# A change to a kernel

A Trainium2 kernel in raw Bass for eight cores. Each change is traced through the code before it is run; then its result is given, and at the end why.

## The inputs

From the reference program:

~~~python
kernel_name = 'mk_macaron_d2_jaxref_r8_62f761'
~~~

The reference program's inputs, by name, type and shape, before any split over the cores:

~~~text
L0_attn_x: float32 [4, 512, 128]
L0_attn_qkv_w: float32 [3072, 128]
L0_attn_out_w: float32 [128, 1024]
L0_attn_bias_p: float32 [16, 1, 1]
L0_attn_bias_a: float32 [16, 1, 1]
L0_attn_rope_freqs: float32 [32]
L0_ffn_gate_w: float32 [32, 128]
L0_ffn_gate_b: float32 [32]
L0_ffn_w1: float32 [32, 129, 512]
L0_ffn_w2: float32 [32, 513, 128]
L1_attn_Wq: float32 [128, 128]
L1_attn_Wk: float32 [128, 128]
L1_attn_Wv: float32 [128, 128]
L1_attn_Wo: float32 [128, 128]
L1_ffn_w_gate: float32 [352, 128]
L1_ffn_w_up: float32 [352, 128]
L1_ffn_w_down: float32 [128, 352]
~~~

## The kernel

This version passes the check below. Parts that the changes do not touch are left out, as marked.

~~~python
import math
from contextlib import ExitStack
import numpy as np
import concourse.bass as bass
from concourse import mybir
F32 = mybir.dt.float32
I32 = mybir.dt.int32
F32R = mybir.dt.float32r
ALU = mybir.AluOpType
ACT = mybir.ActivationFunctionType
AX = mybir.AxisListType
NCORES = 8
P = 128
B, S, D = 4, 512, 128
TB = S // P
TO = TB // 2
# ... lines 17 to 20 left out
NJ = 4
NR = E // NJ
NC1 = H1 // P
# ... lines 24 to 29 left out
NU = 8
# ... lines 31 to 37 left out
        self.e, self.sem, self.n = e, sem, 0
# ... lines 39 to 42 left out
def build(nc, a, out):
    ctx = ExitStack()
    with ctx:
        def sb(name, shape, dt=F32):
            return ctx.enter_context(nc.sbuf_tensor(name, shape, dt))
        def sem(name):
            return ctx.enter_context(nc.semaphore(name))
# ... lines 50 to 52 left out
        xo = sb("xo", [P, TO, D])
        xTo = sb("xTo", [P, SO])
        cst = sb("cst", [P, 80])
        gwT, mine, acol, pcol = cst[:, 0:E], cst[:, 32:34], cst[:, 34:50], cst[:, 50:66]
# ... lines 57 to 67 left out
        mTm = sb("mTm", [P, NJ, NR * NR])
        hTm = sb("hTm", [P, NC1, NJ, NR * NR])
        o_sb = sb("o_sb", [P, D])
        gat = sb("gat", [P, 4, S])
        prob, rest, hsb, expl = gat[:, 0, :], gat[:, 1, :], gat[:, 1, :], gat[:, 2, :]
# ... lines 73 to 85 left out
        st = sb("st", [P, TB, 6])
# ... lines 87 to 94 left out
        rsum = sb("rsum", [P, 2, NU])
        nmax = sb("nmax", [P, 4])
        sums = sb("sums", [P, 4])
        PS = ctx.enter_context(nc.psum_tensor("PS", [P, 8, 512], F32))
# ... lines 99 to 104 left out
        W2 = own(phase2, "W2", [P, E * NC1 * D])
        w2_sb = W2[:, :].rearrange("p (e c d) -> p e c d", e=E, c=NC1)
# ... lines 107 to 122 left out
        LOW = (low_bits[:, 0, :], low_bits[:, 1, :])
        COSP = (qcos[:, :], kcs[:, 0, :])
        SINP = (gat[:, 3, :], kcs[:, 1, :])
        HIGH = (scr[:, 5, :], gat[:, 1, :])
# ... lines 127 to 132 left out
        RB1 = own(phase2, "RB1", [P, TO, P])
        K4 = own(phase2, "K4", [P, 4, S], F32R)
        Q4 = own(phase2, "Q4", [P, 4, SO])
        wo1 = own(phase2, "wo1", [P, 4, D])
        wqk1 = own(phase2, "wqk1", [P, 2, 4, P])
        wv1 = own(phase2, "wv1", [P, D])
        phase2.close()
        phase1.close()
        QP1 = own(phase1, "QP1", [P, 4, 4, SO], F32R)
        SS1 = own(phase1, "SS1", [P, 3, S])
        VS1 = own(phase1, "VS1", [P, 4, 4, 4, 32])
        q_xs, q_m, q_e = (own(phase1, n, [P, 2, 2 * I4]) for n in ("q_xs", "q_m", "q_e"))
        q_sc, q_ri = (own(phase1, n, [P, 2, 2 * I4 // BLK]) for n in ("q_sc", "q_ri"))
        f_sg, f_h = (own(phase1, n, [P, 2, 2, I4]) for n in ("f_sg", "f_h"))
        f_hq = own(phase1, "f_hq", [P, 2, 2, I4P])
        f_hT = own(phase1, "f_hT", [P, 2, 2, 3, P])
        phase1.close()
        s_bar = sem("stage_ended")
        s_dve, s_pool = sem("dve_own"), sem("pool_own")
        s_ldx, s_ldc = sem("x_loaded"), sem("constants_loaded")
        s_ldd, s_ldg = sem("fp4_down_loaded"), [sem(f"fp4_{n}_loaded") for n in ("gate", "up")]
        s_ldb, s_ldq = sem("expert_biases_loaded"), sem("wqkv_loaded")
        s_ldo = sem("wo0_loaded")
        s_w1 = [sem(f"w1_experts{g}_loaded") for g in range(NR)]
        s_w2 = [sem(f"w2_experts{g}_loaded") for g in range(NR)]
        s_ld1 = sem("attn1_weights_loaded")
        s_idt, s_io, s_hmk, s_zer, s_sl1 = (sem("ident_ready"), sem("iotas_ready"), sem("head_mask_ready"), sem("masks_zeroed"),
                                            sem("sel1_ready"))
        s_d1, s_dm = sem("key_minus_query_ready"), sem("causal_tables_ready")
        s_gwz, s_gw = sem("gate_pads_zeroed"), sem("gate_ready")
        s_st, s_ln, s_std, s_xn = sem("stats_ready"), sem("variance_ready"), sem("std_ready"), sem("xn_ready")
        s_tp, s_xT = sem("xT_in_psum"), sem("xT_ready")
        s_lg, s_nm, s_ex, s_C = sem("logits_ready"), sem("logit_max_ready"), sem("logit_exp_ready"), sem("C_ready")
        s_rct, s_rcc = sem("reciprocal_rows_in_psum"), sem("reciprocal_rows_ready")
        s_lgx, s_rc, s_CT2 = sem("logits_for_exp_ready"), sem("logit_sum_reciprocals_ready"), sem("CT_second_half_ready")
        s_ctp, s_CT, s_mps, s_mT = sem("CT_in_psum"), sem("CT_ready"), sem("merged_in_psum"), sem("merged_ready")
        s_h, s_hg, s_htp, s_hT = sem("hidden_in_psum"), sem("hidden_ready"), sem("hiddenT_in_psum"), sem("hiddenT_ready")
        s_ops, s_o, s_y0 = sem("expert_out_in_psum"), sem("expert_out_ready"), sem("moe_y_in_psum")
# ... lines 171 to 174 left out
        s_q1, s_qx, s_qh = sem("h0_scaled"), sem("quantised_x_ready"), [sem(f"quantised_h{p}_ready") for p in range(2)]
        s_h1x, s_h1a = sem("h1_part_scaled"), sem("h1_part_magnitude_ready")
        s_ga, s_up, s_sg, s_hm, s_tph, s_hqT, s_dn = (sem("gate_in_psum"), sem("up_in_psum"), sem("silu_ready"), sem("h_ready"), sem("hqT_in_psum"),
                                                sem("hqT_ready"), sem("down_in_psum"))
        s_eps, s_wo1z, s_xTo = sem("eps_ready"), sem("wo1_zeroed"), sem("own_xT_ready")
        s_fin, s_out = sem("out_tiles_ready"), sem("out_stored")
        block = ctx.enter_context(nc.Block())
        def end_stage(e):
            e.drain().then_inc(s_bar, 1)
        def wait_stage(e, k):
            at(e, s_bar, 5 * k)
        def barrier(e, k):
            end_stage(e)
            wait_stage(e, k)
        XN_BEFORE = (0, 4, 8, 12, 16, 20)
# ... lines 190 to 199 stand in the diff
            last.then_inc(s_ln, 1)
            e.wait_ge(s_std, l + 1)
            ch(e.reciprocal(rstd[:, 0:tiles], std[:, 0:tiles]))
        def ln_apply(e, src, tiles):
            for t in tiles:
                e.tensor_scalar(xn[:, t, :], src[:, t, :], mv[:, t, 0:1], rstd[:, t:t + 1], ALU.subtract, ALU.mult).then_inc(s_xn, 1)
        def ln_table(e, l):
            e.activation(warm[:, l:l + 1], eps[:, 0:1], ACT.Sqrt)
        def ln_act(e, l, tiles):
            e.wait_ge(s_ln, l + 1)
            e.activation(std[:, 0:tiles], mv[:, 0:tiles, 1], ACT.Sqrt, bias=eps[:, 0:1]).then_inc(s_std, 1)
            e.activation(warm[:, 6 + l:7 + l], eps[:, 0:1], ACT.Silu if l in (3, 5) else ACT.Exp)
            wait_stage(e, l)
        def keep_warm(e, bank, count):
            for _ in range(count):
                e.matmul(PS[:, bank, 0:P], ident[:, :], ident[:, :], start=True, stop=True)
        def xt_pe(e, l, k):
            for t in range(TB):
                e.wait_ge(s_xn, XN_BEFORE[l] + t + 1)
                last = e.transpose(PS[:, t // 2, t % 2 * P:(t % 2 + 1) * P], xn[:, t, :], ident[:, :])
                if t % 2:
                    last.then_inc(s_tp, 1)
        def xt_act(e, k):
            for i in range(2):
                e.wait_ge(s_tp, 2 * k + i + 1)
# ... lines 225 to 230 stand in the diff
            def hidden(half, g):
                e.wait_ge(s_w1[g], 16 * (r + 1))
                for j in range(NJ):
                    last = e.matmul(PS[32 * j:32 * j + NR, H_BANK[half], 0:HALF], mTm[:, j, NR * g:NR * g + NR],
                                    w1_sb[:, NJ * g + j, HALF * half:HALF * (half + 1)], start=False, stop=(g == NR - 1),
                                    skip_group_check=True)
                if g == NR - 1:
                    last.then_inc(s_h, 1)
            def hidden_t(half):
                e.wait_ge(s_hg, 2 * r + half + 1)
                for i in range(2):
                    c = 2 * half + i
# ... lines 243 to 249 stand in the diff
                                        w2_sb[:, NJ * g + j, c, :], start=False, stop=(final and c == chunks[-1]),
                                        skip_group_check=True)
                if final:
                    last.then_inc(s_ops, 1)
            if r == 0:
                e.wait_ge(s_ldc, 16)
                e.wait_ge(s_eps, 2)
            for bank in (LOGITS, LOGITS_EXP):
                e.matmul(PS[:, bank, :], ident[:, :], gb.broadcast_to([P, S]), start=True, stop=False, skip_group_check=True)
            if r == 1:
                keep_warm(e, 2, WARM_LN)
            xt_pe(e, 2 * r, k)
            if r == 0:
                e.wait_ge(s_gw, 1)
            else:
                keep_warm(e, 2, WARM_COPY)
            for bank, done in ((LOGITS, s_lg), (LOGITS_EXP, s_lgx)):
                for i in range(2):
                    e.wait_ge(s_xT, 2 * k + i + 1)
                    last = e.matmul(PS[:, bank, 2 * P * i:2 * P * (i + 1)], gwTp[:, :], xT[:, 2 * P * i:2 * P * (i + 1)],
                                    start=False, stop=(i == 1), skip_group_check=True)
                last.then_inc(done, 1)
# ... lines 272 to 274 left out
            for half in range(2):
                e.matmul(PS[:, H_BANK[half], 0:HALF], sel1[:, :], b1p[:, HALF * half:HALF * (half + 1)], start=True, stop=False,
                         skip_group_check=True)
            e.matmul(PS[:, 3, 0:D], sel1[:, :], b2p, start=True, stop=False, skip_group_check=True)
            if r == 1:
                keep_warm(e, 2, WARM_TOP8)
            e.wait_ge(s_C, r + 1)
            for t in range(TB):
                last = e.transpose(PS[:, CT_BANK[t // 2], t % 2 * P:(t % 2 + 1) * P], prob[:, t * P:(t + 1) * P], ident[:, :])
                if t % 2:
                    last.then_inc(s_ctp, 1)
            e.wait_ge(s_rc, r + 1)
            e.transpose(PS[:, LOGITS, 0:P], rc_rows, ident[:, :]).then_inc(s_rct, 1)
            keep_warm(e, 7, WARM_COPY - 1)
            for t in range(TB):
                e.wait_ge((s_CT, s_CT2)[t // 2], r + 1)
                last = e.matmul(PS[:, 6, 0:P], xn[:, t, :], CT[:, t, :], start=(t == 0), stop=(t == TB - 1))
            last.then_inc(s_mps, 1)
            e.wait_ge(s_mT, r + 1)
            if r == 0:
                for g in range(NR):
                    for half in range(2):
                        hidden(half, g)
                for half in range(2):
                    hidden_t(half)
                e.wait_ge(s_hT, 2)
# ... lines 301 to 307 stand in the diff
                for g in range(NR):
                    if g == NR // 2:
                        hidden_t(0)
                    hidden(1, g)
                e.wait_ge(s_hT, 3)
                for g in range(NR):
                    if g == NR // 2:
                        hidden_t(1)
                    expert_out(range(0, 2), g, False)
                e.wait_ge(s_hT, 4)
                for g in range(NR):
# ... lines 319 to 327 stand in the diff
            ln_act(e, 2 * r, TB)
            xt_act(e, k)
            e.wait_ge(s_nm, r + 1)
            e.wait_ge(s_lgx, r + 1)
            e.activation(expl, PS[:, LOGITS_EXP, :], ACT.Exp, bias=col[:, 0:1], accum_out=col[:, 1:2]).then_inc(s_ex, 1)
            e.wait_ge(s_ctp, 2 * r + 1)
            e.activation(gat[:, 2, 0:2 * P], PS[:, CT_BANK[0], 0:2 * P], ACT.Copy).then_inc(s_CT, 1)
            e.wait_ge(s_rct, r + 1)
            e.activation(rc_cols, PS[:, LOGITS, 0:P], ACT.Copy).then_inc(s_rcc, 1)
            if r == 0:
                prep_act(e)
            for half in range(2):
                e.wait_ge(s_h, 2 * r + half + 1)
                e.activation(hsb[:, HALF * half:HALF * (half + 1)], PS[:, H_BANK[half], 0:HALF], ACT.Gelu).then_inc(s_hg, 1)
            if r == 0:
# ... lines 343 to 347 left out
            e.activation(o_sb[:, :], PS[:, 3, 0:D], ACT.Copy, scale=col[:, 2:3]).then_inc(s_o, 1)
# ... lines 349 to 355 left out
        def moe_dve(e, ch, r):
            ln_dve(e, ch, 2 * r, x, TB)
            wait_stage(e, 2 * r)
            if r == 0:
                e.wait_ge(s_ldc, 16)
                e.wait_ge(s_gwz, 1)
                e.tensor_copy(gwTp[:, :].rearrange("p (j b) -> p j b", j=NJ)[:, :, 0:NR],
                              gwT.rearrange("p (r j) -> p j r", j=NJ)).then_inc(s_gw, 1)
# ... lines 364 to 372 left out
            e.scalar_tensor_tensor(prob, rest, BIG, expl, ALU.is_ge, ALU.mult).then_inc(s_C, 1)
            ch(e.reciprocal(col[:, 2:3], col[:, 1:2]))
            e.tensor_scalar(rc_rows, ident[:, :], 0.0, col[:, 2:3], ALU.mult, ALU.add).then_inc(s_rc, 1)
# ... lines 376 to 383 left out
            merged, rc = (v.rearrange("p (j b) -> p j b", j=NJ)[:, :, 0:NR] for v in (PS[:, 6, 0:P], rc_cols))
            e.tensor_tensor(mTm[:, :, 0::NR + 1], merged, rc, ALU.mult).then_inc(s_mT, 1)
            def hidden_copy(half):
                e.wait_ge(s_htp, 2 * r + half + 1)
                for i in range(2):
                    last = e.tensor_copy(hTm[:, 2 * half + i, :, 0::NR + 1],
                                         PS[:, HT_BANK[half], i * P:(i + 1) * P].rearrange("p (j b) -> p j b", j=NJ)[:, :, 0:NR])
                last.then_inc(s_hT, 1)
            if r == 0:
                prep_tables(e, ch)
                hidden_copy(0)
                hidden_copy(1)
                for h in range(16):
                    table(e, h)
            else:
                e.wait_ge(s_wq, 1)
                e.wait_ge(s_ldg[1], 16)
                weight_scale(e, ch, *gate_up(1))
                weight_round(e, ch, *gate_up(1))
                hidden_copy(0)
                e.wait_ge(s_wq, 2)
                e.wait_ge(s_ldg[0], 16)
# ... lines 406 to 414 stand in the diff
            ch(e.tensor_scalar(sc, sc, 1.0 / 6.0, 1e-12, ALU.mult, ALU.max))
            ch(e.reciprocal(ri, sc))
        def quant_magic(e, ch, src, ri, xs, ex, m):
            ch(e.scalar_tensor_tensor(xs, src, 1.0 - 2.0 ** -22, ri, ALU.mult, ALU.mult))
            ch(e.tensor_scalar(ex, xs.bitcast(I32), 0x7F800000, None, ALU.bitwise_and))
            return e.tensor_scalar(m, ex.bitcast(F32), 1.0, MAGIC, ALU.max, ALU.mult)
        def bc(sc, nb):
            return sc.unsqueeze(2).broadcast_to([sc.shape[0], nb, BLK])
        def blocks(v):
            return v.rearrange("p (n k) -> p n k", k=BLK)
        def weight_operands(rows, nb):
            n = nb * BLK
            return q8_sc[0:rows, 0:nb], q8_ri[0:rows, 0:nb], q8_xs[0:rows, 0:n], q8_e[0:rows, 0:n], q8_m[0:rows, 0:n]
        def weight_scale(e, ch, w, rows, nb):
            sc, ri, xs, ex, m = weight_operands(rows, nb)
            quant_scale(e, ch, blocks(w), sc, ri)
            ch(quant_magic(e, ch, blocks(w), bc(ri, nb), blocks(xs), blocks(ex.bitcast(I32)), blocks(m)))
        def weight_round(e, ch, w, rows, nb):
            sc, ri, xs, ex, m = weight_operands(rows, nb)
            ch(e.tensor_tensor(xs, xs, m, ALU.add))
# ... lines 435 to 447 left out
        def q_operands(r, kind, p):
            nt = UT[r]
            if kind == "x":
                src = dst = blocks(xn[:, nt * p:nt * p + nt, :].rearrange("p t d -> p (t d)"))
                n = nt * D
            else:
                src = blocks(f_h[:, p, 0:nt, :].rearrange("p t i -> p (t i)"))
                dst = f_hq[:, p, 0:nt, 0:I4].rearrange("p t (n k) -> p t n k", k=BLK)
                n = nt * I4
            return src, dst, [v[:, p, 0:n] for v in (q_xs, q_e, q_m)], [v[:, p, 0:n // BLK] for v in (q_sc, q_ri)]
        def quant_round(e, ch, r, kind, p):
            src, dst, (xs, ex, mm), (sc, ri) = q_operands(r, kind, p)
            nb = sc.shape[-1]
            ch(e.tensor_tensor(xs, xs, mm, ALU.add))
# ... lines 462 to 485 left out
        def fp4_pe(e, r):
            nt = UT[r]
            def gate_up(p):
# ... lines 489 to 494 left out
                if p == 0:
                    keep_warm(e, 6, WARM_COPY - 1)
# ... lines 497 to 504 left out
            def down(p):
# ... lines 506 to 513 left out
                keep_warm(e, 1 - p, 2)
                for k in range(nt):
                    e.wait_ge(s_hqT, h_tile(r, p, k) + 1)
                    for c in range(3):
                        last = e.matmul(PS[:, 1 - p, k * D:(k + 1) * D], f_hT[:, p, k, c, :], wd[:, c, :],
                                        start=(c == 0), stop=(c == 2), skip_group_check=True)
                last.then_inc(s_dn, 1)
            keep_warm(e, 6, WARM_QUANT[r])
            for p in range(2):
                gate_up(p)
            keep_warm(e, 6, WARM_H[r])
# ... lines 525 to 545 left out
        def fp4_dve(e, ch, r, l, src_x):
            nt = UT[r]
            def scale(kind, p):
                src, dst, (xs, ex, mm), (sc, ri) = q_operands(r, kind, p)
                quant_scale(e, ch, src, sc, ri)
                return quant_magic(e, ch, src, bc(ri, sc.shape[-1]), blocks(xs), blocks(ex.bitcast(I32)), blocks(mm))
# ... lines 552 to 582 left out
            for i, (k, cols) in enumerate(h1_parts(r)):
# ... lines 584 to 587 left out
                ch(e.scalar_tensor_tensor(t, m, CLAMP, xs, ALU.max, ALU.add))
# ... lines 589 to 592 left out
            for p in range(2):
                e.wait_ge(s_dn, 2 * r + p + 1)
                xv = src_x[:, nt * p:nt * p + nt, :].rearrange("p t d -> p (t d)")
                last = e.scalar_tensor_tensor(xv, PS[:, 1 - p, 0:nt * D], 0.5, xv, ALU.mult, ALU.add)
# ... lines 597 to 603 left out
        BOTH = ("scores_in_psum", "scores_ready", "exp_ready", "recip_ready", "recip_spread", "probsT_in_psum",
# ... lines 605 to 613 left out
        def g_(w, n):
            return names[(w, n)]
        HB = (2, 4)
        NB = (8, 4)
# ... lines 618 to 633 left out
        def score_bank(w, U):
            return U % 2 if w == 0 or U < NU else (0, 1, 4)[U % 3]
        def wait_evac(e, w, U):
            if U < 0:
                return
            n, u = divmod(U, NU)
# ... lines 640 to 642 left out
            else:
                e.wait_ge(g_(w, "probsT_ready"), n * (NU - len(late)) + sum(v not in late for v in range(u + 1)))
        def evac(e, w, n, u):
            e.wait_ge(g_(w, "probsT_in_psum"), n * NU + u + 1)
# ... lines 647 to 650 left out
            src = PS[:, 2 + u % 2, 0:nk * P].rearrange("p (k m) -> p k m", k=nk)
            if u in DVE_EVAC[w]:
                e.tensor_copy(dst, src).then_inc(g_(w, "probsT_ready_dve"), 1)
            else:
                e.activation(dst, src, ACT.Copy).then_inc(g_(w, "probsT_ready"), 1)
# ... lines 656 to 664 left out
        def att_pe(e, w):
            def scores(n, u):
                U = n * NU + u
                bank = score_bank(w, U)
                if w == 1 and U == NU:
                    e.wait_ge(g_(1, "k_low"), 3)
                else:
                    at(e, g_(w, "scores_ready"), U - 1 if w == 0 or U < NU else U - 2)
# ... lines 673 to 704 left out
            def v_proj(n):
                if n >= EARLY_V:
                    e.wait_ge(g_(0, "q_rotated"), min(n + 3, NB[0]))
                for t in range(TB):
                    last = e.matmul(PS[:, v_bank(n), t * P:(t + 1) * P], xT[:, t * P:(t + 1) * P], wqkv[:, n, 2, :], start=True, stop=True,
                                    skip_group_check=True)
                last.then_inc(g_(0, "v_in_psum"), 1)
            def proj1(n, k):
                if (n, k) in ((2, 1), (3, 0)):
                    e.wait_ge(g_(1, QK[k] + "_low"), 1)
                rhs = (xTo, xT)[k]
                e.matmul(qk1_bank(n, k), wqk1[:, k, n, :], rhs[:, :], start=True, stop=True)\
                    .then_inc(g_(1, QK[k] + "_in_psum"), 1)
            def probs_t(n, u):
                U = n * NU + u
                wait_evac(e, w, U - 2)
                if w == 1 and n == 0:
                    keep_warm(e, 2 + u % 2, WARM_STEP)
                e.wait_ge(g_(w, "exp_ready"), U + 1)
# ... lines 724 to 726 left out
            def pv(n, k):
                if k == 0:
                    wait_evac(e, w, (n + 1) * NU - 1)
                    if DVE_EVAC[w]:
                        wait_evac(e, w, n * NU + DVE_EVAC[w][-1])
# ... lines 732 to 737 left out
                for h in range(HB[w]):
                    lhs = V0(n)[:, k, M * h:M * h + M] if w == 0 else VS1[:, n, k, h, :]
                    last = e.matmul(PS[M * h:M * h + M, 6, q0:q1], lhs, PT[w][n % 2][:, h, k, q0:q1],
                                    start=(k == 0), stop=(k == 3), skip_group_check=True)
# ... lines 742 to 753 left out
            def y(n):
                e.wait_ge(g_(w, "outT_ready"), n + 1)
                if (w, n) == (1, 0):
                    e.wait_ge(g_(1, "k_low"), 4)
                y_tiles(n, range(QT[w]))
            def y_tiles(n, tiles):
                rhs = wo1[:, n, :] if w == 1 else wo0[:, n, :]
                for t in tiles:
                    last = e.matmul(PS[:, 7, t * P:(t + 1) * P], OT[:, t * P:(t + 1) * P], rhs,
                                    start=(n == 0 and t == 0), stop=(n == NB[w] - 1), skip_group_check=True)
                last.then_inc(g_(w, "y_in_psum"), 1)
            N = NB[w]
            if w == 0:
                keep_warm(e, 7, 10)
                xt_pe(e, 1, 1)
                keep_warm(e, 7, WARM_COPY)
                e.wait_ge(s_ldq, 16)
                e.wait_ge(s_xT, 4)
                proj(0, 1)
                proj(0, 0)
                v_proj(0)
                proj(1, 1)
# ... lines 776 to 782 stand in the diff
                e.wait_ge(s_xT, 8)
                proj1(0, 1)
                e.wait_ge(s_xTo, 1)
# ... lines 786 to 797 stand in the diff
            if w == 0:
# ... lines 799 to 804 stand in the diff
                e.wait_ge(g_(1, "all_v_ready"), 1)
            for n in range(N):
                for u in range(NU):
                    ahead = n * NU + u + (3 if w == 1 and n * NU + u >= NU - 2 else 2)
                    while done <= min(ahead, N * NU - 1):
                        scores(done // NU, done % NU)
                        done += 1
                    if w == 0:
                        if u in (0, 2) and n + 2 < N:
                            proj(n + 2, 1 if u == 0 else 0)
                        if n == 0 and u in (1, 3):
                            v_proj(2 + u // 2)
                        if u == 7 and n >= EARLY_V:
                            v_proj(n)
                    for k in range(4):
                        if n >= 1 and u == PV_AT[k]:
                            pv(n - 1, k)
                    if n >= 1 and u == RSUMS_AT:
                        rsums(n - 1)
                    if n >= 2 and u == Y_AT:
                        y(n - 2)
                    if u >= T_LAG:
# ... lines 827 to 835 stand in the diff
                e.wait_ge(g_(w, "v_ready"), N)
                e.wait_ge(g_(w, "outT_ready"), N - 1)
                M = P // HB[w]
                nk = TB if w == 0 else KEYS[i] // P
                for k in range(nk):
                    for h in range(HB[w]):
                        lhs = V0(N - 1)[:, k, M * h:M * h + M] if w == 0 else VS1[:, N - 1, k, h, :]
                        last = e.matmul(PS[M * h:M * h + M, bank, 0:q1 - q0], lhs, PT[w][(N - 1) % 2][:, h, k, q0:q1],
                                        start=(k == 0), stop=(k == nk - 1), skip_group_check=True)
                last.then_inc(g_(w, "out_in_psum"), 1)
                if i == 0:
                    rsums(N - 1)
            for i, (q0, q1, bank) in enumerate(LAST[w]):
                e.wait_ge(g_(w, "outT_ready"), N + i)
                y_tiles(N - 1, range(q0 // P, q1 // P))
        SCALED = (2, 3)
        def scaled_buffer(w):
            return lambda U: (SS, SS1)[w][:, U % SCALED[w], :]
        def att_act(e, w):
            N = NB[w]
            scaled = scaled_buffer(w)
            def exps(n, u):
                U = n * NU + u
# ... lines 859 to 861 left out
                e.activation(PP[:, u % 4, 0:wd_], scaled(U)[:, 0:wd_], ACT.Exp, bias=nmax[:, u % 4:u % 4 + 1],
                             scale=-1.0, accum_out=sums[:, u % 4:u % 4 + 1]).then_inc(g_(w, "exp_ready"), 1)
# ... lines 864 to 879 left out
            def high(n, k):
                e.wait_ge(g_(0, QK[k] + "_ready"), n + 1)
                wait_stacked(e, k, n - 1)
                if k == 1:
                    at(e, g_(0, "scores_in_psum"), (n - 1) * NU)
# ... lines 885 to 910 left out
            for n in range(N):
                for u in range(NU):
                    exps(n, u)
                    m, v = divmod(n * NU + u - EVAC_LAG, NU)
# ... lines 915 to 920 left out
                    if w == 0:
# ... lines 922 to 925 left out
                        for m, k in {0: {0: ((1, 1),), 2: ((1, 0),), 5: ((2, 1),)}, 1: {0: ((2, 0),), 5: ((3, 1),), 7: ((3, 0),)}}\
                                .get(n, {5: ((n + 2, 1),), 7: ((n + 2, 0),)}).get(u, ()):
                            if m < N:
                                high(m, k)
            for u in range(NU - EVAC_LAG, NU):
                evac(e, w, N - 1, u)
                if w == 0 and u == NU - 2:
                    v_copy(N - 1)
            rsums(N - 1)
        SWAPPED = ((0, 1), (1, 1), (1, 0))
        def add(e, n, k):
            e.wait_ge(g_(0, QK[k] + "_rotated"), n + 1)
            e.tensor_tensor(K_FIRST if (n, k) == (0, 1) else cos_part(n, k), cos_part(n, k), sin_part(n, k),
                            ALU.subtract if (n, k) in SWAPPED else ALU.add).then_inc(g_(0, QK[k] + "_ready"), 1)
# ... lines 940 to 947 left out
        def att_dve(e, ch, w):
            N = NB[w]
            ns = SCALED[w]
            scaled = scaled_buffer(w)
            def recip(n, u):
                e.reciprocal(rsum[:, n % 2, u:u + 1], sums[:, u % 4:u % 4 + 1]).then_inc(g_(w, "recip_ready"), 1)
            def step(n, u):
                U = n * NU + u
                e.wait_ge(g_(w, "scores_in_psum"), U + 1)
                if U >= ns:
                    e.wait_ge(g_(w, "exp_ready"), U - ns + 1)
                    recip((U - ns) // NU, (U - ns) % NU)
# ... lines 960 to 969 left out
                e.tensor_tensor_reduce(scaled(U)[:, 0:wd_], PS[:, score_bank(w, U), 0:wd_], bias, scale=scale, scalar=BIG, op0=ALU.add,
                                       op1=ALU.min, accum_out=nmax[:, u % 4:u % 4 + 1]).then_inc(g_(w, "scores_ready"), 1)
            def out_t(n):
                e.wait_ge(g_(w, "out_in_psum"), n + 1)
                e.wait_ge(g_(w, "rsum_ready"), n + 1)
                at(e, g_(w, "y_in_psum"), n)
                wd_ = QT[w] * P
                e.tensor_tensor(OT[:, 0:wd_], PS[:, 6, 0:wd_], RS[:, 0:wd_], ALU.mult).then_inc(g_(w, "outT_ready"), 1)
# ... lines 978 to 1004 left out
            if w == 0:
# ... lines 1006 to 1010 left out
                add(e, 0, 0)
# ... lines 1012 to 1014 left out
            else:
# ... lines 1016 to 1019 left out
                ch(e.tensor_scalar(xo3, xt3[:, 1:3, :], mine[:, 1:2], None, ALU.mult))
                e.scalar_tensor_tensor(xo3, xt3[:, 0::3, :], mine[:, 0:1], xo3, ALU.mult, ALU.add).then_inc(s_xTo, 1)
# ... lines 1022 to 1024 left out
            for n in range(N):
                for u in range(NU):
                    step(n, u)
                    if w == 0:
                        if n == 0 and u == 0:
                            add(e, 1, 1)
                            cos_only(1, 0)
                        k_at = 3 if n == 0 else 2
                        for k, part in {k_at: ((1, 0), (1, 1), (1, 2)), 4: ((0, 0), (0, 1)), 5: ((0, 2),)}.get(u, ()):
                            if n + 2 < N:
                                rope(n + 2, k, part)
                    if w == 1:
                        split = {0: (1, 1), 1: (1, 0), 2: (2, 0), 3: (2, 1), 5: (3, 0), 6: (3, 1)}
                        if n == 0 and u in split:
                            low1(*split[u])
                        if n == 0 and u in (0, 2):
                            mask_first((2 + u // 2,))
                    m, v = divmod(n * NU + u - ns, NU)
                    if m >= 0 and v in DVE_EVAC[w]:
                        evac(e, w, m, v)
                    if u == OUT_AT and n >= 2:
                        out_t(n - 2)
# ... lines 1047 to 1064 stand in the diff
            ch(e.tensor_tensor(xv, PS[:, 7, 0:QT[w] * P], xv, ALU.add))
        def att_pool(e, ch, w):
            N = NB[w]
            def spread(n):
                e.wait_ge(g_(w, "recip_ready"), (n + 1) * NU)
                at(e, g_(w, "rsum_in_psum"), n)
                shape = [P, QT[w], HB[w], P // HB[w]]
                e.tensor_tensor(RBW[w][:, :, :].rearrange("p t (h m) -> p t h m", h=HB[w]),
                                rsum[:, n % 2, 0:NU].rearrange("p (h t) -> p t h", t=QT[w]).unsqueeze(3).broadcast_to(shape),
                                one[:, 0:1].unsqueeze(2).unsqueeze(3).broadcast_to(shape), ALU.mult).then_inc(g_(w, "recip_spread"), 1)
            def masks(n):
                e.wait_ge(g_(1, "q_low"), n + 1)
                shape = [P, 4, SO]
                e.tensor_tensor(QP1[:, n, :, :], Q4[:, n, :].unsqueeze(1).broadcast_to(shape),
                                hmask4[:, :].unsqueeze(2).broadcast_to(shape), ALU.mult).then_inc(g_(1, "q_masked"), 1)
            if w == 0:
                sin_pool(e, 0, 1)
                add(e, 0, 1)
                sin_pool(e, 1, 1)
                low(e, 1, 1)
                sin_pool(e, 1, 0)
# ... lines 1086 to 1092 stand in the diff
                                  V1[:, :, 32 * n:32 * n + 32].rearrange("p k (j d) -> p k j d", j=4)).then_inc(g_(1, "v_ready"), 1)
                    if n == 0:
                        masks(1)
            for n in range(N):
                if n >= 1:
                    spread(n - 1)
                if n + 2 < N:
                    if w == 1:
                        masks(n + 2)
                    else:
                        for k in (1, 0):
                            add(e, n + 2, k)
                            low(e, n + 2, k)
            spread(N - 1)
        def stacks(e, n, k, part):
            src = (HIGH[k], LOW[k])[part]
            e.wait_ge(g_(0, QK[k] + ("_high", "_low")[part]), n)
            for h in range(2):
                if k == 0:
                    p0 = 64 * part
                    e.dma_start(QS0[n % 2][p0:p0 + 64, h, :].bitcast(F32), src[h::2, :]).then_inc(g_(0, "q_stacked"), 16)
                else:
                    dst = (KH0, KL0)[part][n % 2]
                    for c in (0, 64):
                        e.dma_start(dst[c:c + 64, h, :].bitcast(F32), src[h::2, :]).then_inc(g_(0, "k_stacked"), 16)
        def att0_sp(e):
            done = 0
            for n in range(1, NB[0]):
# ... lines 1121 to 1124 left out
                while done < NR - 2 and (done + 1) * NJ * H1 <= heads * WIN:
                    e.wait_ge(g_(0, "scores_ready"), heads * TB)
                    w1_load(e, done)
                    done += 1
            e.wait_ge(g_(0, "out_in_psum"), EARLY_V)
            w1_load(e, NR - 1)
            for g in range(done, NR - 3):
                e.wait_ge(g_(0, "scores_ready"), -(-(g + 1) * NJ * H1 // WIN) * TB)
# ... lines 1133 to 1141 left out
            w1_load(e, NR - 3)
            e.wait_ge(g_(0, "scores_in_psum"), 7 * NU)
            w2_load(e, 1)
            e.wait_ge(g_(0, "scores_ready"), 8 * NU)
            w1_load(e, NR - 2)
            e.wait_ge(g_(0, "scores_in_psum"), 8 * NU)
            w2_load(e, 5)
            e.wait_ge(g_(0, "out_in_psum"), 7)
            for g in (2, 3, 4):
                w2_load(e, g)
            e.wait_ge(g_(0, "out_in_psum"), 9)
            for g in (6, 7):
                w2_load(e, g)
            e.wait_ge(g_(0, "outT_ready"), NB[0] + 1)
            fp4_load(e, 0)
        def fp4_load(e, half):
            e.dma_start(wraw[0:GR, 4 * half:4 * half + 4, :], a["wgu"][half].rearrange("(j p) d -> p j d", p=GR)).then_inc(s_ldg[half], 16)
        def w1_load(e, g):
            n = NJ * H1
            e.dma_start(W1[:, n * g:n * (g + 1)], a["w1"][g]).then_inc(s_w1[g], 16)
# ... lines 1162 to 1167 stand in the diff
                            pattern=[[-1, P]], channel_multiplier=1).then_inc(s_idt, 1)
            e.memset(mTm[:, :, :], 0.0).then_inc(s_zer, 1)
            e.memset(hTm[:, :, :, :], 0.0).then_inc(s_zer, 1)
            ch(e.memset(sel1[:, :], 0.0))
            e.wait_ge(s_idt, 1)
            e.tensor_copy(sel1[:, :].rearrange("p (j b) -> p j b", j=NJ)[:, :, 0:NR],
                          ident[0:E, 0:E].rearrange("p (r j) -> p j r", j=NJ)).then_inc(s_sl1, 1)
            e.iota(cosT[:, :], [[1, S]], base=0, channel_multiplier=0, allow_small_or_imprecise_dtypes=True).then_inc(s_io, 1)
            ch(e.iota(dist[:, :], [[1, WIN]], base=-3 * P, channel_multiplier=-1, allow_small_or_imprecise_dtypes=True))
            for c in range(2):
                e.affine_select(out=d1[:, c, :], in_=dist[:, c * WIN // 2:(c + 1) * WIN // 2], compare_op=ALU.is_ge, fill=-1e30,
                                base=3 * P - c * WIN // 2, pattern=[[-1, WIN // 2]], channel_multiplier=1).then_inc(s_d1, 1)
            ch(e.memset(hmask[:, :], 1.0))
            ch(e.affine_select(out=hmask[:, :], in_=hmask[:, :], compare_op=ALU.is_ge, fill=0.0, base=0,
                               pattern=[[-8, 16]], channel_multiplier=1))
# ... lines 1183 to 1190 left out
        def prep_tables(e, ch):
# ... lines 1192 to 1195 left out
            ch(e.tensor_scalar(k, ang, 1.0 / TWO_PI, RND, ALU.mult, ALU.add))
            ch(e.tensor_scalar(k, k, RND, None, ALU.subtract))
            ch(e.scalar_tensor_tensor(r, k, -C1, ang, ALU.mult, ALU.add))
            ch(e.scalar_tensor_tensor(r, k, -C2, r, ALU.mult, ALU.add))
            ch(e.scalar_tensor_tensor(r, k, -C3, r, ALU.mult, ALU.add))
            ch(e.tensor_scalar(ang, r, math.pi / 2, None, ALU.add))
            ch(e.tensor_scalar(k, ang, math.pi, -TWO_PI, ALU.is_gt, ALU.mult))
            ch(e.tensor_tensor(ang, ang, k, ALU.add))
# ... lines 1204 to 1209 left out
            ch(e.tensor_reduce(hmask4[:, :], hmask[:, :].rearrange("p (c j) -> p j c", j=4), AX.X, ALU.add))
            for h in range(2):
                ch(e.tensor_reduce(parity[:, h:h + 1], ident[:, h::2], AX.X, ALU.add))
# ... lines 1213 to 1219 left out
            for o in range(TO):
                for core in (1, 0):
                    for p0, p1, src in window(P * (TB - 1 - OWN[core][o]), KEYS[o]):
                        dst = Dm[:, KEYS[0] * o + p0:KEYS[0] * o + p1]
                        if core:
                            ch(e.tensor_scalar(dst, src, mine[:, 1:2], None, ALU.mult))
                        else:
                            ch(e.scalar_tensor_tensor(dst, src, mine[:, 0:1], dst, ALU.mult, ALU.add))
# ... lines 1228 to 1236 left out
            e.wait_ge(s_trig, 1)
            e.activation(cosT[:, :], scr[:, 0, :], ACT.Sin).then_inc(s_trg, 1)
            e.activation(sinT[:, :], scr[:, 2, :], ACT.Sin).then_inc(s_trg, 1)
        def prep_pe(e):
            e.wait_ge(s_wq, 1)
            for c in range(3):
                last = e.transpose(PS[:, 6, c * P:(c + 1) * P], wdraw_p[:, c * P:(c + 1) * P], ident[:, :])
            last.then_inc(s_wtp, 1)
            for half, bank in ((1, 2), (0, 1)):
                e.wait_ge(s_wq, 3 - half)
                for j in range(4):
                    last = e.transpose(PS[:, bank, j * GR:(j + 1) * GR], wraw[0:GR, 4 * half + j, :], ident[0:GR, 0:GR])
                last.then_inc(s_wtp, 1)
        @block.sync
        def _(sp):
# ... lines 1252 to 1259 stand in the diff
            att0_sp(sp)
            wait_stage(sp, 2)
            barrier(sp, 3)
            sp.wait_ge(s_wo1z, 1)
            sp.dma_start(wqk1[:, :, :, :], a["Wqk"].rearrange("k p n m -> p k n m")).then_inc(s_ld1, 16)
            sp.dma_start(wv1[:, :], a["Wv"]).then_inc(s_ld1, 16)
            for j in range(4):
                sp.dma_start(wo1[32 * j:32 * j + 8, :, :], a["Wo"].rearrange("(g j d) n -> j d g n", j=4, d=8)[j]).then_inc(s_ld1, 16)
            barrier(sp, 4)
            barrier(sp, 5)
            for t in range(TO):
                sp.wait_ge(s_fin, t + 1)
                sp.dma_start(out[t], xo[:, t, :]).then_inc(s_out, 16)
            sp.wait_ge(s_out, 16 * TO)
        @block.gpsimd
        def _(pool):
            ch = Chain(pool, s_pool)
            pool.memset(gwTp[:, :], 0.0).then_inc(s_gwz, 1)
            pool.memset(one[:, :], 1.0).then_inc(s_eps, 1)
            pool.memset(eps[:, :], LN_EPS).then_inc(s_eps, 1)
            pool.wait_ge(s_eps, 2)
            consts_pool(pool, ch)
# ... lines 1282 to 1287 stand in the diff
            barrier(pool, 4)
            att_pool(pool, ch, 1)
            barrier(pool, 5)
            fp4_pool(pool, ch, 1)
        @block.scalar
        def _(act):
            act.dma_start(cst[:, :], a["cst"]).then_inc(s_ldc, 16)
            act.dma_start(b12[:, :], a["b12"]).then_inc(s_ldb, 16)
            act.wait_ge(s_eps, 2)
            ln_table(act, 0)
            moe_act(act, 0, 0)
            end_stage(act)
            ln_act(act, 1, TB)
            att_act(act, 0)
            ln_table(act, 2)
            end_stage(act)
# ... lines 1304 to 1327 left out
        def _(dve):
# ... lines 1329 to 1340 left out
            fp4_dve(dve, ch, 1, 5, xo)
def kernel(**inputs):
# ... lines 1343 to 1353 left out
    w1, w2 = t["L0_ffn_w1"], t["L0_ffn_w2"]
    gate_b = _np.zeros((NJ, 32), _np.float32)
    gate_b[:, 0:NR] = t["L0_ffn_gate_b"].reshape(NR, NJ).T
    shared = {
        "wqkv": _np.concatenate([qk, v], axis=2),
        "wo0": t["L0_attn_out_w"].reshape(D, 8, P).transpose(2, 1, 0),
        "w1": w1[:, 0:D].reshape(NR, NJ, D, P, NC1).transpose(0, 2, 1, 4, 3).reshape(NR, D, NJ * H1),
        "w2": w2[:, 0:H1].reshape(NR, NJ, P, NC1 * D).transpose(0, 2, 1, 3).reshape(NR, P, NJ * NC1 * D),
        "b12": _np.concatenate([w1[:, D].reshape(E, P, NC1).transpose(0, 2, 1).reshape(E, H1), w2[:, H1]], axis=1),
# ... lines 1363 to 1372 left out
    for c in range(NCORES):
        mine = cst.copy()
        mine[:, 32 + c % 2] = 1.0
        xp = t["L0_attn_x"][c // 2].reshape(TB, P, D).transpose(1, 0, 2).reshape(P, TB * D)
        maps.append({**shared, "in_x": _np.ascontiguousarray(xp), "in_cst": mine})
# ... lines 1378 to 1387 left out
~~~

## The check

Each version is built for the chip and then run in the instruction-level simulator with its race detector on. The run must end, and the outputs must be finite and agree with the reference within bounds. A version can fail by a data race, a semaphore race, a deadlock, NaN or inf, wrong values, a read of memory that it has not written, or a refusal by the build. The simulator fills memory that was never written with NaN and refuses most reads of bytes that still belong to an earlier tile. The race detector takes semaphore waits and drains, with what follows from them, as order. Queue order serves between TensorE's matmuls and transposes, except in the row-tile case below; on another engine it does not order a compute instruction's write after an earlier compute instruction's read, whatever the distance. It also counts as data races, when nothing orders them, two engines on one PSUM bank and 32-partition quadrant, reads included; two matmuls from different row tiles of one tiling mode into one bank and quadrant; and two Pool instructions in which different Q7 cores both read or both write the same 16 partitions, the cores being counted from each operand's start partition. A wait on an engine's compute instruction covers its earlier compute instructions. Most reads of SBUF or PSUM bytes last written under another tensor's name are refused, padding included.

## Change 1, to the kernel above

~~~diff
--- before.py
+++ after.py
@@ -190,10 +190,13 @@
         def ln_dve(e, ch, l, src, tiles):
             ln_stats(e, ch, l, src, tiles)
             ln_apply(e, src, range(tiles))
+        def ln_tiles(e, src, tiles):
+            for t in tiles:
+                last = e.bn_stats(st[:, t, :], src[:, t, :])
+            return last
         def ln_stats(e, ch, l, src, tiles):
-            for t in range(tiles):
-                last = e.bn_stats(st[:, t, :], src[:, t, :])
-            last.then_inc(s_st, 1)
+            if l not in (1, 3):
+                ln_tiles(e, src, range(tiles)).then_inc(s_st, 1)
             e.wait_ge(s_st, l + 1)
             for t in range(tiles):
                 last = e.bn_aggr(mv[:, t, :], st[:, t, :])
@@ -225,6 +228,7 @@
                 e.activation(xT[:, 2 * P * i:2 * P * (i + 1)], PS[:, i, 0:2 * P], ACT.Copy).then_inc(s_xT, 1)
         WARM_LN, WARM_COPY, WARM_TOP8, WARM_QUANT, WARM_H, WARM_STEP = 3, 4, 5, (22, 14), (28, 10), 3
         HALF = H1 // 2
+        Y0_BANK = (7, 4)
         LOGITS, LOGITS_EXP = 4, 5
         CT_BANK, HT_BANK, H_BANK = (5, 2), (2, 5), (1, 0)
         def moe_pe(e, r, k):
@@ -243,7 +247,7 @@
                     last = e.transpose(PS[:, HT_BANK[half], i * P:(i + 1) * P], hsb[:, c * P:(c + 1) * P], ident[:, :])
                 last.then_inc(s_htp, 1)
             def expert_out(chunks, g, final):
-                e.wait_ge(s_w2[g], 16 * (r + 1))
+                e.wait_ge(s_w2[g], 16 * (r + (1 if g < NR - 1 else chunks[0] // 2 + 1 if r == 0 else 2)))
                 for c in chunks:
                     for j in range(NJ):
                         last = e.matmul(PS[32 * j:32 * j + NR, 3, 0:D], hTm[:, c, j, NR * g:NR * g + NR],
@@ -301,7 +305,11 @@
                 for g in range(NR):
                     if g >= NR // 2:
                         keep_warm(e, 7, WARM_COPY)
-                    expert_out(range(NC1), g, g == NR - 1)
+                    if g < NR - 1:
+                        expert_out(range(NC1), g, False)
+                    else:
+                        expert_out(range(0, 2), g, False)
+                        expert_out(range(2, NC1), g, True)
             else:
                 for g in range(NR):
                     hidden(0, g)
@@ -319,9 +327,10 @@
                     expert_out(range(2, 4), g, g == NR - 1)
             e.wait_ge(s_o, r + 1)
             for t in range(TB):
-                last = e.matmul(PS[:, 7, t * P:(t + 1) * P], prob[:, t * P:(t + 1) * P], o_sb[:, :], start=True, stop=True,
-                                skip_group_check=True)
-            last.then_inc(s_y0, 1)
+                last = e.matmul(PS[:, Y0_BANK[t // 2], t % 2 * P:(t % 2 + 1) * P], prob[:, t * P:(t + 1) * P], o_sb[:, :], start=True,
+                                stop=True, skip_group_check=True)
+                if t % 2:
+                    last.then_inc(s_y0, 1)
             if r == 1:
                 prep_pe(e)
         def moe_act(e, r, k):
@@ -406,9 +415,12 @@
                 weight_scale(e, ch, *gate_up(0))
                 hidden_copy(1)
                 weight_round(e, ch, *gate_up(0))
-            e.wait_ge(s_y0, r + 1)
-            xv = x[:, :, :].rearrange("p t d -> p (t d)")
-            ch(e.scalar_tensor_tensor(xv, PS[:, 7, :], 0.5, xv, ALU.mult, ALU.add))
+            for i in range(2):
+                e.wait_ge(s_y0, 2 * r + i + 1)
+                xv = x[:, 2 * i:2 * i + 2, :].rearrange("p t d -> p (t d)")
+                ch(e.scalar_tensor_tensor(xv, PS[:, Y0_BANK[i], 0:2 * P], 0.5, xv, ALU.mult, ALU.add))
+                last = ln_tiles(e, x, range(2 * i, 2 * i + 2))
+            last.then_inc(s_st, 1)
         MAGIC = 1.5 * 2.0 ** 22
         def quant_scale(e, ch, src, sc, ri):
             ch(e.tensor_reduce(sc, src, AX.X, ALU.max, apply_absolute_value=True))
@@ -776,7 +788,7 @@
                 v_proj(1)
                 proj(1, 0)
             else:
-                keep_warm(e, 7, 8)
+                keep_warm(e, 7, 5)
                 xt_pe(e, 4, 3)
                 keep_warm(e, 7, WARM_COPY)
                 e.wait_ge(s_ld1, 16 * 6)
@@ -786,12 +798,10 @@
                 proj1(0, 0)
                 proj1(1, 1)
                 proj1(1, 0)
-                proj1(2, 0)
                 for t in range(TB):
                     last = e.matmul(PS[:, 3, t * P:(t + 1) * P], xT[:, t * P:(t + 1) * P], wv1[:, :], start=True, stop=True,
                                     skip_group_check=True)
                 last.then_inc(g_(1, "v_in_psum"), 1)
-                proj1(3, 1)
             scores(0, 0)
             scores(0, 1)
             done = 2
@@ -799,6 +809,8 @@
                 e.wait_ge(g_(0, "v_ready"), 2)
                 e.wait_ge(s_ldo, 16)
             else:
+                proj1(2, 0)
+                proj1(3, 1)
                 proj1(2, 1)
                 proj1(3, 0)
                 e.wait_ge(g_(1, "k_low"), 2)
@@ -827,9 +839,12 @@
                         probs_t(n, u - T_LAG)
                     elif n >= 1:
                         probs_t(n - 1, NU + u - T_LAG)
+            if w == 1:
+                y(N - 2)
             for u in range(NU - T_LAG, NU):
                 probs_t(N - 1, u)
-            y(N - 2)
+            if w == 0:
+                y(N - 2)
             for i, (q0, q1, bank) in enumerate(LAST[w]):
                 for u in (max(v for v in range(NU) if v % QT[w] < q1 // P), *DVE_EVAC[w]):
                     wait_evac(e, w, (N - 1) * NU + u)
@@ -1047,18 +1062,23 @@
             for v in DVE_EVAC[w]:
                 if v + ns >= NU:
                     evac(e, w, N - 1, v)
-            for u in range(NU - ns, NU):
-                e.wait_ge(g_(w, "exp_ready"), (N - 1) * NU + u + 1)
-                recip(N - 1, u)
-            out_t(N - 2)
+            def recip_rest():
+                for u in range(NU - ns, NU):
+                    e.wait_ge(g_(w, "exp_ready"), (N - 1) * NU + u + 1)
+                    recip(N - 1, u)
+            if w == 0:
+                recip_rest()
+                out_t(N - 2)
+            else:
+                out_t(N - 2)
+                recip_rest()
+                ch(e.tensor_scalar(xo[:, :, :], x[:, 1:3, :], mine[:, 1:2], None, ALU.mult))
+                ch(e.scalar_tensor_tensor(xo[:, :, :], x[:, 0::3, :], mine[:, 0:1], xo[:, :, :], ALU.mult, ALU.add))
             for i, (q0, q1, bank) in enumerate(LAST[w]):
                 e.wait_ge(g_(w, "out_in_psum"), N + i)
                 e.wait_ge(g_(w, "rsum_ready"), N)
                 e.wait_ge(g_(w, "y_in_psum"), N - 1)
                 e.tensor_tensor(OT[:, q0:q1], PS[:, bank, 0:q1 - q0], RS[:, q0:q1], ALU.mult).then_inc(g_(w, "outT_ready"), 1)
-            if w == 1:
-                ch(e.tensor_scalar(xo[:, :, :], x[:, 1:3, :], mine[:, 1:2], None, ALU.mult))
-                ch(e.scalar_tensor_tensor(xo[:, :, :], x[:, 0::3, :], mine[:, 0:1], xo[:, :, :], ALU.mult, ALU.add))
             e.wait_ge(g_(w, "y_in_psum"), N + 1)
             xr = (x, xo)[w]
             xv = xr[:, :, :].rearrange("p t d -> p (t d)")
@@ -1086,7 +1106,6 @@
                 add(e, 1, 0)
                 low(e, 1, 0)
             else:
-                ch(e.memset(VS1[:, :, :, :, :], 0.0))
                 e.wait_ge(g_(1, "all_v_ready"), 1)
                 for n in range(N):
                     e.tensor_copy(VS1[:, n, :, :, 0:8],
@@ -1162,6 +1181,10 @@
         def w2_load(e, g):
             n = NJ * NC1 * D
             e.dma_start(W2[:, n * g:n * (g + 1)], a["w2"][g]).then_inc(s_w2[g], 16)
+        def w2_halves(e, g):
+            src = a["w2"][g].rearrange("p (j c d) -> p j c d", j=NJ, c=NC1)
+            for c in (0, 2):
+                e.dma_start(w2_sb[:, NJ * g:NJ * (g + 1), c:c + 2, :], src[:, :, c:c + 2, :]).then_inc(s_w2[g], 16)
         def consts_pool(e, ch):
             ch(e.memset(ident[:, :], 0.0))
             e.affine_select(out=ident[:, :], in_=ident[:, :], compare_op=ALU.not_equal, fill=1.0, base=0,
@@ -1252,8 +1275,9 @@
             sp.dma_start(x[:, :, :].rearrange("p t d -> p (t d)"), a["x"]).then_inc(s_ldx, 16)
             for g in range(NR):
                 w1_load(sp, g)
-            for g in range(NR):
+            for g in range(NR - 1):
                 w2_load(sp, g)
+            w2_halves(sp, NR - 1)
             sp.dma_start(wqkv[:, :, :, :].rearrange("p n k m -> p n (k m)"), a["wqkv"].rearrange("n p m -> p n m")).then_inc(s_ldq, 16)
             sp.dma_start(wo0[:, :, :], a["wo0"]).then_inc(s_ldo, 16)
             barrier(sp, 1)
@@ -1282,6 +1306,8 @@
             barrier(pool, 1)
             att_pool(pool, ch, 0)
             barrier(pool, 2)
+            pool.wait_ge(s_h, 4)
+            ch(pool.memset(VS1[:, :, :, :, :], 0.0))
             barrier(pool, 3)
             pool.memset(wo1[:, :, :], 0.0).then_inc(s_wo1z, 1)
             fp4_pool(pool, ch, 0)
~~~

### Trace

1. The diff, hunk by hunk.
- `ln_tiles` is split out of `ln_stats`; for l = 1 and 3 the stats (buffer `st`, semaphore `s_st`) come from elsewhere.
- `Y0_BANK = (7, 4)` is added.
- `expert_out` has a new wait value on `s_w2[g]`.
- Round 0, g = 7 is cut into chunks 0-1 and 2-3.
- MoE y goes to banks 7 and 4, with two `s_y0` increments per round.
- The DVE residual runs in two halves, with `bn_stats` after each.
- Attention 1 has fewer warm matmuls; `proj1(2, 0)` and `proj1(3, 1)` move behind the first scores.
- For w = 1, `y(N - 2)` moves before the last `probs_t`; on DVE `out_t(N - 2)` moves before the last reciprocals, and the `xo` build moves up.
- The `VS1` memset moves to the Pool stage between barriers 2 and 3, behind `s_h` 4.
- `w2_halves` loads expert group 7 by two DMAs, both incrementing `s_w2[7]`.

2. `s_st` counts. l = 0 increments in `ln_stats` (1). The end of MoE 0 increments (2), and l = 1 waits for 2. l = 2 gives 3, the end of MoE 1 gives 4, and l = 3 waits for 4. l = 4 gives 5, l = 5 gives 6. Each count has one source, all on DVE. `x` is written through `ch(...)` before `ln_tiles` reads it. The four slices of `st` are written once each, long after the previous `bn_aggr`, with chained instructions between. This closes.

3. MoE y banks. Does bank 4 still have a reader when PE writes it? Bank 4 is `LOGITS`. Its last reader is the ACT copy into `rc_cols`, which increments `s_rcc`; the same ACT queue later writes `o_sb` with `s_o`. PE does `e.wait_ge(s_o, r + 1)` first, and a wait on an engine's compute instruction covers its earlier compute instructions. The DVE logits reads precede `s_C`, on which PE waited. The increments are t = 1 and t = 3, so round 0 gives 1, 2 and round 1 gives 3, 4; DVE waits `2 * r + i + 1` = 1, 2, 3, 4. While DVE reads bank 7, PE writes bank 4, a different bank. In round 1 `prep_pe` uses banks 6, 2 and 1. Closed.

4. Semaphore value for the split group. In `expert_out`, g < 7 waits `16 * (r + 1)`: 16 in round 0, 32 in round 1. For g = 7 in round 0 the value is `16 * (chunks[0] // 2 + 1)`: 16 for `range(0, 2)`, 32 for `range(2, NC1)` with NC1 = 4. In round 1 it is 16 * 3 = 48, after `w2_load(e, 7)` adds the third 16. The totals agree, so no wait starves.

5. Which increment meets the 16? `w2_halves` runs `for c in (0, 2): e.dma_start(w2_sb[:, NJ * g:NJ * (g + 1), c:c + 2, :], ...).then_inc(s_w2[g], 16)`. Nothing on SP waits between the two starts. Both are in flight with one semaphore, `s_w2[7]`. PE, before reading `w2_sb[:, 28:32, 0:2, :]`, waits for 16 and for nothing more.
Is the first DMA's completion implied by issue order on the SP queue? The Trainium skill's page "DMA: Bandwidth & Descriptors" says completion is not FIFO per issuing engine, that only the full increment means the data has landed, and that with two DMAs sharing a semaphore an earlier count can be filled by the later DMA's engine completions; it asks for one semaphore per in-flight slot. With 16 engines, for instance, 10 increments from the c = 0 DMA and 6 from the c = 2 DMA make 16 while six engines' shares of chunks 0-1 are still missing. A whole completion of the c = 2 DMA would give 16 as well. The wait can therefore be met by different increments.

6. Does another wait close step 5 on the PE side? Before g = 7 PE has waited on `s_w2[0]` to `s_w2[6]`, `s_hT` and `s_h`; those name other DMAs or compute. The later wait for 32 comes after the chunk 0-1 matmuls. The printed lines that bring `s_w2[7]` to 32 are the same two DMAs. Contrast `s_ld1`, where PE waits for the sum `16 * 6` of all six loads, and `s_out`, also a full sum; neither uses an intermediate count. The suspicion stands: a wait of 16 on a semaphore with two unordered 16s.

7. Shapes of the halves. The destination is [128, 4, 2, 128] with partitions in dim 0, and the source has the same order from `(j c d)`, which matches `w2_sb` per group: `E * NC1 * D` split as `NJ * NC1 * D` per g. Legal.

8. Attention 1 tail. PE now does `y(2)` before `probs_t(3, u)` for the last u; `y(2)` waits `outT_ready` 3. DVE gives it in `out_t(2)`, which waits `out_in_psum` 3 and `rsum_ready` 3, both from work issued in the n = 3 loop. Moving `recip_rest` behind `out_t(2)` removes no input of it, since `spread(2)` needs only reciprocals of n = 2. The tail `evac(e, w, N - 1, v)` for `v + ns >= NU` stands on DVE before `out_t(2)`; whether such a v also lies at or above `NU - T_LAG` depends on `DVE_EVAC[1]` and `T_LAG`, lines left out. The lines shown do not give a cycle.

9. The `xo` build now precedes the `LAST` loop, still chained, and `x` is not written there. The `proj1` moves stay on one PE queue; `qk1_bank` is left out.

10. `VS1` memset. It waits `s_h` 4, the last round-1 hidden matmuls, so reads of `W1` are over; which buffers it lies on is in omitted lines. Order to its use is by `ch` and barrier 3, then the same Pool engine's copies behind `all_v_ready`.

11. Weighing. Step 5 is met in round 0, ahead of every attention 1 question, and comes from the two DMAs and the intermediate wait alone, on every schedule. The unread evacuation constants in step 8 are only possible and come later. The same fault also leaves the matmul reads of chunks 0-1 unordered with the c = 0 DMA, but its form is a wait that either increment can satisfy. The forecast is a semaphore race on `s_w2[7]`.

Verdict before the run: it fails with a semaphore race (chance of passing: 8 in 100).

### Result

The version failed with a semaphore race.

~~~text
SemaphoreRace: PE (I-1482) waits for semaphore $126 w2_experts7_loaded >= 16, which can be met by SP (I-68) (incremented it to 16) and also by SP (I-69) (incremented it to 32): on hardware the wait may pass after either.
~~~

## Trying a fix

Step 5 found it. I-68 and I-69 on SP are the c = 0 and c = 2 starts of `w2_halves`; I-1482 on PE is the wait of `expert_out(range(0, 2), 7, False)` for `w2_experts7_loaded` >= 16. Each half needs its own semaphore.

~~~diff
--- before.py
+++ after.py
@@ -156,4 +156,5 @@
         s_w1 = [sem(f"w1_experts{g}_loaded") for g in range(NR)]
         s_w2 = [sem(f"w2_experts{g}_loaded") for g in range(NR)]
+        s_w2u = sem("w2_experts7_upper_loaded")
         s_ld1 = sem("attn1_weights_loaded")
         s_idt, s_io, s_hmk, s_zer, s_sl1 = (sem("ident_ready"), sem("iotas_ready"), sem("head_mask_ready"), sem("masks_zeroed"),
@@ -248,5 +249,7 @@
                 last.then_inc(s_htp, 1)
             def expert_out(chunks, g, final):
-                e.wait_ge(s_w2[g], 16 * (r + (1 if g < NR - 1 else chunks[0] // 2 + 1 if r == 0 else 2)))
+                e.wait_ge(s_w2[g], 16 * (r + 1))
+                if r == 0 and g == NR - 1 and chunks[0] == 2:
+                    e.wait_ge(s_w2u, 16)
                 for c in chunks:
                     for j in range(NJ):
@@ -1184,6 +1187,6 @@
         def w2_halves(e, g):
             src = a["w2"][g].rearrange("p (j c d) -> p j c d", j=NJ, c=NC1)
-            for c in (0, 2):
-                e.dma_start(w2_sb[:, NJ * g:NJ * (g + 1), c:c + 2, :], src[:, :, c:c + 2, :]).then_inc(s_w2[g], 16)
+            for c, loaded in ((0, s_w2[g]), (2, s_w2u)):
+                e.dma_start(w2_sb[:, NJ * g:NJ * (g + 1), c:c + 2, :], src[:, :, c:c + 2, :]).then_inc(loaded, 16)
         def consts_pool(e, ch):
             ch(e.memset(ident[:, :], 0.0))
~~~

In round 0 only the c = 0 DMA raises `s_w2[7]` to 16, and only the c = 2 DMA raises `s_w2u` to 16, so each wait has one source. The reload of group 7 brings `s_w2[7]` to 32, which round 1 now awaits in place of 48. One more semaphore is taken. The remaining risk is a fault hidden so far: the attention 1 tail, where `y(N - 2)` precedes the last `probs_t`, depends on left-out evacuation constants. Chance of passing: 85 in 100.

The patched version passed the check.

The pass confirms that a semaphore per half removes the race; the patched version was not run on a chip. It cures the fault and keeps the split with both loads in flight, at the price of one semaphore. In the cause, "Each half needs its own semaphore" is too strong: a wait for 32 before chunks 0-1 would also be sound, but would give up their early start. The second call's repeated wait for `s_w2[7]` is already met.

## Why change 1 failed

The deciding rule is in the Trainium skill's page "DMA: Bandwidth & Descriptors": completion is not FIFO per issuing engine, and two DMAs in flight on one semaphore can fill each other's count. Before the change, one `w2_load` per round filled group 7, so `16 * (r + 1)` was always the full sum of the loads started. A chip could be harmed too: the page reports stale reads on trn2 for this pattern.

The trace in hindsight. Step 5 decided it: two starts without a wait between them, one semaphore, and a wait at half of their sum. Step 6 rightly found no other wait that separates the halves, and its `s_ld1` count holds: two loads plus four in the loop make `16 * 6`.

One detail of step 6 is false: the printed PE code does not wait on `s_h`, which its own `hidden` matmuls increment; it waits on `s_hg`, which the Gelu on ACT increments. The conclusion of step 6 stands, since neither count comes from the two loads. Step 4's sums, 16, 32 and 48, agree with the code, but they only rule out starvation.

Step 8 left the reordered attention 1 tail open because `DVE_EVAC` and `T_LAG` are not printed, step 9 left `qk1_bank`, and step 10 the placement of `VS1`. The patched version differs only in the semaphore lines, so its pass settles those doubts for the check.

To carry over. When one load is split into two DMAs on the same semaphore, check every wait below the full sum: unless the second DMA starts only after the first has landed, or after that wait, such a wait does not tell which half has landed.
